# A change to a kernel

A Trainium2 kernel in raw Bass. Each change is traced through the code before it is run; then its result is given, and at the end why.

## The inputs

The reference program's inputs, by name, type and shape:

~~~text
L0_attn_hidden_states: float32 [1, 1024, 512]
L0_attn_Wq: float32 [4096, 512]
L0_attn_bq: float32 [4096]
L0_attn_Wk: float32 [1024, 512]
L0_attn_bk: float32 [1024]
L0_attn_Wv: float32 [1024, 512]
L0_attn_bv: float32 [1024]
L0_attn_Wo: float32 [512, 4096]
L0_attn_M: float32 [8, 128, 128]
L0_attn_z: float32 [8, 128]
L0_ffn_ln_w: float32 [512]
L0_ffn_gate_w: float32 [1792, 512]
L0_ffn_up_w: float32 [1792, 512]
L0_ffn_down_w: float32 [512, 1792]
L1_attn_Wqkv: float32 [512, 544]
L1_attn_Wo: float32 [512, 512]
L1_ffn_base_W: float32 [512, 512]
L1_ffn_gate_W: float32 [28, 512]
L1_ffn_lora_A: float32 [28, 8, 512]
L1_ffn_lora_B: float32 [28, 512, 8]
~~~

## The kernel

This version passes the check below. Parts that the changes do not touch are left out, as marked.

~~~python
from contextlib import ExitStack
import numpy as np
import concourse.bass as bass
from concourse import mybir
F32 = mybir.dt.float32
F32R = mybir.dt.float32r
BF16 = mybir.dt.bfloat16
U32 = mybir.dt.uint32
ALU = mybir.AluOpType
ACT = mybir.ActivationFunctionType
X = mybir.AxisListType.X
P = 128
S = 1024
HID = 512
NT = S // P
KC = HID // P
BANK = 512
LN_EPS = 1e-5
H0, D0, G0 = 8, 128, 4
DEN_EPS = 1e-6
INNER = 1792
NJ = INNER // P
RMS_EPS = 1e-5
HALF = 4
WCH = 2 * KC * P + HID
GW, UW, DW = 0, KC * P, 2 * KC * P
RAW_BUFS = 3
WBUFS = 3
WO_BUFS = 4
WSUM_BUFS = 3
HEADS_AT = (0, 2, 5, 8)
H1, D1 = 32, 16
PAIRS = H1 // 2
SCALE = float(D1) ** -0.5
STK = 64
BIAS_ROWS = 6
QHI, QLO = BIAS_ROWS, BIAS_ROWS + 2 * D1
VW = 32
S1_BUFS, S2_BUFS, P_BUFS = 3, 2, 12
LEAD, DELAY = 3, 3
EARLY_FROM = 3
NE, RANK, SCALING = 28, 8, 2.0
ER = NE * RANK
LG = NE + ER
PHASES = 4
def split12(v):
    v = np.asarray(v, np.float32)
    hi = ((v.view(np.uint32) + np.uint32(0x800)) & np.uint32(0xFFFFF000)).view(np.float32)
    return hi, (v - hi).astype(np.float32)
def constants():
# ... lines 51 to 65 left out
    return {
# ... lines 67 to 71 left out
        "c_iota": np.tile(np.arange(NE, dtype=np.float32), (P, 1)),
# ... lines 73 to 87 left out
def row_maxima_order():
    order = []
    for t in range(NT):
        items = [(t, n) for n in range(len(score_pieces(t)))]
        if t == 1 or t >= 3:
            order += items[:DELAY] + [(t - 1, len(score_pieces(t - 1)))] + items[DELAY:]
        else:
            order += items
        if t in (1, NT - 1):
            order.append((t, len(items)))
    return order
# ... lines 99 to 118 left out
    for last in left:
        slots[start[NT - 1] - LEAD][3][0].append(last)
    enter, busy, at = [], set(), 0
    for t in range(NT):
        at = max(at, (t + 1) * (t + 2) - 1 + 2)
# ... lines 124 to 128 left out
        at = max(enter[t] + 8, start[NT - 1])
        while at in busy:
# ... lines 131 to 145 left out
        for step, after, place in steps:
            slots[enter[t] + after][4][place].append((t, step))
        for step, after, place in steps3:
# ... lines 149 to 151 left out
def build(nc, A, out):
    ctx = ExitStack()
    with ctx:
        def sb(name, shape, dt=F32):
            return ctx.enter_context(nc.sbuf_tensor(name, shape, dt))
        def sem(name):
            return ctx.enter_context(nc.semaphore(name))
        def sems(name, n):
            return [sem(f"{name}{i}") for i in range(n)]
        x = sb("x", [P, NT, HID])
        nx = sb("nx", [P, 2, 2, HID])
# ... lines 163 to 190 left out
        c_at = b_at + 32 * kib + 512
        room = 158 * kib + 512
        sb("arena", [P, room // 4])
        def at(name, start, kb, shape, dt=F32):
            size = int(np.prod(shape[1:])) * mybir.dt.size(dt)
            assert start + int(kb * kib) + size <= b_at + room, (name, start + kb * kib + size - b_at - room)
            return nc.alloc_sbuf_tensor_at(name, shape, dt, offset=start + int(kb * kib))
        mt_hi = at("mt_hi", b_at, 0, [P, KC, S], F32R)
        mt_lo = at("mt_lo", b_at, 16, [P, KC, S], F32R)
        we_hi = at("we_hi", b_at, 0, [P, KC, HID + LG], F32R)
        we_lo = at("we_lo", b_at, 12, [P, KC, HID + LG], F32R)
        lb_hi = at("lb_hi", b_at, 24, [ER // 2, 2, HID], F32R)
        lb_lo = at("lb_lo", b_at, 28, [ER // 2, 2, HID], F32R)
        wq_hi = at("wq_hi", c_at, 0, [P, KC, H0 * D0], F32R)
        wq_lo = at("wq_lo", c_at, 16, [P, KC, H0 * D0], F32R)
        wo0_raw = at("wo0_raw", b_at, 0, [P, WO_BUFS, G0, HID])
        m_raw = at("m_raw", c_at, 40, [P, H0, D0])
        m_hi = at("m_hi", c_at, 44, [P, H0, D0], F32R)
        m_lo = at("m_lo", c_at, 48, [P, H0, D0], F32R)
        wsum_hi = at("wsum_hi", c_at, 32, [P, WSUM_BUFS, HID], F32R)
        wsum_lo = at("wsum_lo", c_at, 52, [P, WSUM_BUFS, HID], F32R)
        bq_b = at("bq_b", c_at, 58, [P, H0 * D0])
        z_b = at("z_b", c_at, 62, [P, H0 * D0])
        q0 = at("q0", c_at, 66, [P, H0 * D0])
        e0 = at("e0", c_at, 70, [P, H0 * D0])
        sig = at("sig", c_at, 74, [P, 2, H0 * D0])
        prod = at("prod", c_at, 82, [P, H0 * D0])
        sigt_hi = at("sigt_hi", c_at, 86, [P, H0, P], F32R)
        sigt_lo = at("sigt_lo", c_at, 90, [P, H0, P], F32R)
        mw_hi = at("mw_hi", c_at, 94, [P, H0, HID], F32R)
        mw_lo = at("mw_lo", c_at, 110, [P, H0, HID], F32R)
        wq_raw = at("wq_raw", c_at, 110, [P, KC, H0 * D0])
        mask_raw = at("mask_raw", c_at, 94, [P, 3, P])
        wf_hi = at("wf_hi", c_at, 0, [P, WBUFS, WCH], F32R)
        wf_lo = at("wf_lo", c_at, 18, [P, WBUFS, WCH], F32R)
        wf_raw = at("wf_raw", c_at, 36, [P, RAW_BUFS, WCH])
        silu = at("silu", c_at, 58, [P, 2, HALF * P])
        hid = at("hid", c_at, 62, [P, 2, HALF * P])
        hid_hi = at("hid_hi", c_at, 66, [P, 2, HALF * P], F32R)
        hid_lo = at("hid_lo", c_at, 70, [P, 2, HALF * P], F32R)
        wkv_raw = at("wkv_raw", c_at, 80, [P, KC, HID + 2 * D1])
        wkv_hi = at("wkv_hi", c_at, 89, [P, KC, HID + 2 * D1], F32R)
# ... lines 233 to 251 left out
        psum = ctx.enter_context(nc.psum_tensor("psum", [P, 8, BANK], F32))
        TR = [psum[:, b, :] for b in (6, 7, 6, 4)]
        Q0, SIGT, Y0 = psum[:, 0:2, :], psum[:, 2:4, :], [psum[:, 4, :], psum[:, 5, :]]
        GATE, UP, Y1 = psum[:, 0, :], psum[:, 1, :], psum[:, 2:6, :]
        QP, KVP, STKT = [psum[:, 0, :], psum[:, 1, :]], psum[:, 7, 0:2 * D1], [psum[:, 4, :], psum[:, 5, :]]
        S1 = [psum[:, b, :] for b in (2, 3, 7)]
        S2 = [psum[:, b, :] for b in range(4)]
        PV, BG = psum[:, 5:7, :], psum[:, 4, :]
        O3, L3 = [psum[:, b, :] for b in (0, 1, 5, 6)], [psum[:, 2, 0:LG], psum[:, 3, 0:LG]]
        HT = psum[:, 7, 0:2 * P]
        x_in = sems("x_in", NT)
        id_in, mask_in, bz_in, m_in, tab_in, lnw_in = map(sem, ("id_in", "mask_in", "bz_in", "m_in", "tab_in", "lnw_in"))
        wq_in = sems("wq_in", KC)
        wo0_in = sems("wo0_in", WO_BUFS)
        wf_in = sems("wf_in", RAW_BUFS)
        wkv_in, wo1_in, lb_in = sem("wkv_in"), sem("wo1_in"), sem("lb_in")
        we_in = sems("we_in", 2)
        pre_var, pre_rstd, nx_ready, tr_done, nt_hi_ready, nt_ready = (
            sems(n, PHASES) for n in ("pre_var", "pre_rstd", "nx_ready", "tr_done", "nt_hi_ready", "nt_ready"))
        nx_unscaled = sem("nx_unscaled")
        y_done, post_var, post_rstd, delta_ready, x_ready = (
            sems(n, PHASES) for n in ("y_done", "post_var", "post_rstd", "delta_ready", "x_ready"))
        dve_step, act_step, pool_step = sem("dve_step"), sem("act_step"), sem("pool_step")
        mask_ready = sem("mask_ready")
        wq_hi_ready, wq_ready, m_hi_ready, m_ready = map(sem, ("wq_hi_ready", "wq_ready", "m_hi_ready", "m_ready"))
        wsum_hi_ready, mw_done, mw_hi_ready, mw_ready = map(
            sem, ("wsum_hi_ready", "mw_done", "mw_hi_ready", "mw_ready"))
        q0_done, q0_ready, q0_exp, q0_relu, sig_ready, prod_ready, den_ready, sig_scaled = map(
            sem, ("q0_done", "q0_ready", "q0_exp", "q0_relu", "sig_ready", "prod_ready", "den_ready", "sig_scaled"))
        sigt_done, sigt_hi_ready, sigt_ready = map(sem, ("sigt_done", "sigt_hi_ready", "sigt_ready"))
        wf_hi_ready, wf_ready, g_done, u_done, silu_ready, hid_f_ready, hid_hi_ready, hid_ready, down_done = map(
            sem, ("wf_hi_ready", "wf_ready", "g_done", "u_done", "silu_ready", "hid_f_ready", "hid_hi_ready",
                  "hid_ready", "down_done"))
        wsum_ready, wsum_lo_ready = sems("wsum_ready", 2), sems("wsum_lo_ready", 2)
        wkv_hi_ready, wkv_ready, wo1_hi_ready, wo1_ready = map(
            sem, ("wkv_hi_ready", "wkv_ready", "wo1_hi_ready", "wo1_ready"))
        qkv_done, q_hi_ready, k_hi_ready, v_ready, qs_ready, ks_ready, pads_ready, qs_bias = map(
            sem, ("qkv_done", "q_hi_ready", "k_hi_ready", "v_ready", "qs_ready", "ks_ready", "pads_ready", "qs_bias"))
        ktr_done, kt_ready, qtr_done, qt_act, qt_dve = map(sem, ("ktr_done", "kt_ready", "qtr_done", "qt_act", "qt_dve"))
        s1_done, s1_read, shift_ready, shift_t_ready = map(sem, ("s1_done", "s1_read", "shift_ready", "shift_t_ready"))
        shift_in = sems("shift_in", 2)
        s2_done, p_ready, pv_done, o_read = map(sem, ("s2_done", "p_ready", "pv_done", "o_read"))
        bg_o, bg_o_read, bg_a, at_hi_ready, bg_a_read = map(sem, ("bg_o", "bg_o_read", "bg_a", "at_hi_ready", "bg_a_read"))
        we_hi_ready, we_ready, lb_hi_ready, lb_ready = map(sem, ("we_hi_ready", "we_ready", "lb_hi_ready", "lb_ready"))
        l3_done, gap_ready, gap_exp, hs_ready, ht_done, ht_hi_ready, ht_ready = map(
            sem, ("l3_done", "gap_ready", "gap_exp", "hs_ready", "ht_done", "ht_hi_ready", "ht_ready"))
        out_sem = sem("out_sem")
        slots, turned3_before, projected_before = attention_slots()
        pieces = [score_pieces(t) for t in range(NT)]
# ... lines 301 to 310 left out
        def s1_bank(use):
            return S1[use % (S1_BUFS if use >= s1_first else 2)]
        def s2_bank(use):
            return S2[use % (S2_BUFS if use < last_use else 4)]
        def cols(t):
            return slice(t * P, (t + 1) * P)
        def tile_transpose(p, t):
            if p in (1, 2):
                return mt_hi[:, :, cols(t)], mt_lo[:, :, cols(t)]
            if p == 3:
                return qt[:, 0:KC, cols(t)], qt[:, KC:2 * KC, cols(t)]
            return nt_hi[:, t % 2], nt_lo[:, t % 2]
        def delta_of(p, t):
            if p == 1 and t % HALF >= 2:
                return nx[:, 1, t % 2, :]
            return (delta3 if p == 3 else delta)[:, t % 2, :]
        def f32(ap):
            return ap.bitcast(F32)
        block = ctx.enter_context(nc.Block())
        @block.sync
        def _(sp):
# ... lines 332 to 334 left out
            for k in range(KC):
                sp.dma_start(wq_raw[:, k, :], A["wq"][:, k, :]).then_inc(wq_in[k], 16)
            sp.dma_start(bq_b[:], A["bq"].broadcast_to([P, H0 * D0])).then_inc(bz_in, 16)
            sp.dma_start(z_b[:], A["z"].broadcast_to([P, H0 * D0])).then_inc(bz_in, 16)
            sp.dma_start(mask_raw[:], A["c_masks"]).then_inc(mask_in, 16)
            sp.dma_start(m_raw[:], A["m"]).then_inc(m_in, 16)
            for h in range(H0):
                if 1 <= h < NT - 1:
                    sp.dma_start(x[:, h + 1, :], A["x"][0, (h + 1) * P:(h + 2) * P, :]).then_inc(x_in[h + 1], 16)
                if h >= WO_BUFS:
                    sp.wait_ge(wsum_lo_ready[h % 2], (h - WO_BUFS) // 2 + 1)
                sp.dma_start(wo0_raw[:, h % WO_BUFS], A["wo0"][h].rearrange("p (g n) -> p g n", g=G0))\
                  .then_inc(wo0_in[h % WO_BUFS], 16)
                if h == 1:
                    sp.dma_start(lnw[:], A["lnw"].broadcast_to([P, HID])).then_inc(lnw_in, 16)
            sp.dma_start(kbias[:], A["c_kbias"]).then_inc(tab_in, 16)
            sp.dma_start(w0[:], A["c_w0"]).then_inc(tab_in, 16)
            sp.dma_start(iota[:], A["c_iota"]).then_inc(tab_in, 16)
            for c in range(2 * NJ):
                if c == 0:
                    sp.wait_ge(mw_ready, H0)
                    for q in range(2):
                        sp.wait_ge(wsum_lo_ready[q], H0 // 2)
                if c >= RAW_BUFS:
                    sp.wait_ge(wf_ready, c - RAW_BUFS + 1)
                sp.dma_start(wf_raw[:, c % RAW_BUFS, :], A["wf"][c % NJ]).then_inc(wf_in[c % RAW_BUFS], 16)
                if c == 4:
                    sp.wait_ge(y_done[0], NT)
                    sp.dma_start(wkv_raw[:], A["wkv"]).then_inc(wkv_in, 16)
                    sp.dma_start(qbias[:].rearrange("p t h b -> p t (h b)"), A["c_qbias"]).then_inc(tab_in, 16)
            for t in range(NT):
                sp.wait_ge(shift_t_ready, t + 1)
# ... lines 367 to 393 left out
        def _(dve):
            steps = [0]
            def link(ins):
                steps[0] += 1
                ins.then_inc(dve_step, 1)
                dve.wait_ge(dve_step, steps[0])
            def stats(kind, i, src, ready):
                link(dve.bn_stats(bn[:, kind, i, :], src))
                link(dve.bn_aggr(mv[:, kind, i, :], bn[:, kind, i, :]))
                v = mv[:, kind, i, 1:2]
                if kind == 0 and i // NT == 1:
                    ins = dve.tensor_scalar(ve[:, kind, i:i + 1], v, 1.0 + RMS_EPS, LN_EPS * RMS_EPS, ALU.mult, ALU.add)
                else:
                    ins = dve.tensor_scalar(ve[:, kind, i:i + 1], v, LN_EPS, None, ALU.add)
                ins.then_inc(ready, 1)
            def pre_stats(p, t):
                if p == 0:
                    dve.wait_ge(x_in[t], 16)
                else:
                    dve.wait_ge(x_ready[p - 1], t + 1)
                stats(0, p * NT + t, x[:, t, :], pre_var[p])
            def pre_norm(p, t):
                i = p * NT + t
                dve.wait_ge(pre_rstd[p], t + 1)
                if t >= 2:
                    dve.wait_ge(tr_done[p], t - 1)
                dve.tensor_scalar(nx[:, int(p == 1), t % 2, :], x[:, t, :], mv[:, 0, i, 0:1], rstd[:, 0, i:i + 1],
                                  ALU.subtract, ALU.mult).then_inc(nx_unscaled if p == 1 else nx_ready[p], 1)
            def pre_lo(p, t):
                hi, lo = tile_transpose(p, t)
                dve.wait_ge(nt_hi_ready[p], t + 1)
                dve.tensor_tensor(lo, TR[p].rearrange("p (k n) -> p k n", k=KC), f32(hi), ALU.subtract)\
                   .then_inc(nt_ready[p], 1)
            def post_stats(p, t, y):
                dve.wait_ge(y_done[p], t + 1)
                stats(1, p * NT + t, y, post_var[p])
            def wq_low(k):
                dve.wait_ge(wq_hi_ready, k + 1)
                dve.tensor_tensor(wq_lo[:, k, :], wq_raw[:, k, :], f32(wq_hi[:, k, :]), ALU.subtract)\
                   .then_inc(wq_ready, 1)
            def wo_sum(h):
                dve.wait_ge(wo0_in[h % WO_BUFS], 16 * (h // WO_BUFS + 1))
                w = wo0_raw[:, h % WO_BUFS]
                link(dve.tensor_tensor(w[:, 0:2], w[:, 0:2], w[:, 2:4], ALU.add))
                dve.tensor_tensor(w[:, 0], w[:, 0], w[:, 1], ALU.add).then_inc(wsum_ready[0], 1)
            def wo_low(h):
                dve.wait_ge(wsum_hi_ready, h + 1)
                if h >= WSUM_BUFS:
                    dve.wait_ge(mw_done, h - WSUM_BUFS + 1)
                dve.tensor_tensor(wsum_lo[:, h % WSUM_BUFS], wo0_raw[:, h % WO_BUFS, 0],
                                 f32(wsum_hi[:, h % WSUM_BUFS]), ALU.subtract)\
                   .then_inc(wsum_lo_ready[0], 1)
            def mw_low(h):
                dve.wait_ge(mw_hi_ready, h + 1)
                dve.tensor_tensor(mw_lo[:, h, :], Y0[h % 2], f32(mw_hi[:, h, :]), ALU.subtract).then_inc(mw_ready, 1)
            def q_bias(t):
                dve.wait_ge(q0_done, t + 1)
                if t == 0:
                    dve.wait_ge(bz_in, 32)
                if t:
                    dve.wait_ge(q0_exp, t)
                    dve.wait_ge(q0_relu, t)
                dve.tensor_tensor(q0[:], Q0.rearrange("p a n -> p (a n)"), bq_b[:], ALU.add).then_inc(q0_ready, 1)
            def sigma(t):
                dve.wait_ge(q0_exp, t + 1)
                dve.wait_ge(q0_relu, t + 1)
                if t >= 2:
                    dve.wait_ge(sigt_done, t - 1)
                dve.scalar_tensor_tensor(sig[:, t % 2, :], e0[:], 1.0, q0[:], ALU.min, ALU.add).then_inc(sig_ready, 1)
            def denominator(t):
                dve.wait_ge(prod_ready, t + 1)
                link(dve.tensor_reduce(den[:, t, 0, :], prod[:].rearrange("p (h d) -> p h d", h=H0), X, ALU.add))
                link(dve.tensor_scalar(den[:, t, 1, :], den[:, t, 0, :], DEN_EPS, None, ALU.add))
                dve.reciprocal(den[:, t, 2, :], den[:, t, 1, :]).then_inc(den_ready, 1)
            def sig_low(t):
                dve.wait_ge(sigt_hi_ready, t + 1)
                dve.tensor_tensor(sigt_lo[:], SIGT.rearrange("p a (h n) -> p (a h) n", h=H0 // 2), f32(sigt_hi[:]),
                                  ALU.subtract).then_inc(sigt_ready, 1)
            def hidden(c):
                dve.wait_ge(silu_ready, c + 1)
                dve.wait_ge(u_done, c + 1)
                if c >= 2:
                    dve.wait_ge(hid_ready, c - 1)
                dve.tensor_tensor(hid[:, c % 2, :], silu[:, c % 2, :], UP, ALU.mult).then_inc(hid_f_ready, 1)
            def hidden_low(c):
                dve.wait_ge(hid_hi_ready, c + 1)
                dve.tensor_tensor(hid_lo[:, c % 2, :], hid[:, c % 2, :], f32(hid_hi[:, c % 2, :]), ALU.subtract)\
                   .then_inc(hid_ready, 1)
            pre_stats(0, 0)
# ... lines 483 to 490 left out
            for i in range(NT + 2):
                if i == NT + 1:
                    hidden(0)
                if 3 <= i:
                    pre_stats(1, i - 3)
                if i + 2 < NT:
                    pre_stats(0, i + 2)
                if 3 <= i:
                    pre_norm(1, i - 3)
                first, last = (HEADS_AT[i], HEADS_AT[i + 1]) if i < 3 else (0, 0)
                if i == 0:
                    wo_sum(0)
                    dve.wait_ge(mask_in, 16)
                    dve.tensor_copy(masks[:], mask_raw[:]).then_inc(mask_ready, 1)
                    wo_low(0)
                if i == 1:
                    wo_sum(4)
                    wo_low(2)
                    wo_low(4)
                if i == 2:
                    wo_low(6)
                if i < NT:
                    q_bias(i)
                for h in range(first, min(first + 2, last)):
                    mw_low(h)
                if i + 2 < NT:
                    pre_norm(0, i + 2)
                if i < NT:
                    sigma(i)
                for h in range(first + 2, last):
                    mw_low(h)
                if i == 0:
                    wo_sum(2)
                if i == 1:
                    wo_sum(6)
                if 2 <= i:
                    post_stats(0, i - 2, Y0[i % 2])
                if 3 <= i:
                    pre_lo(1, i - 3)
                if i + 2 < NT:
                    pre_lo(0, i + 2)
                if 1 <= i <= NT:
                    sig_low(i - 1)
                if i < NT:
                    denominator(i)
            def y1(t):
                return Y1[:, t % HALF, :]
# ... lines 538 to 559 left out
            def q_low(t):
                dve.wait_ge(q_hi_ready, t + 1)
                s = qs[:, t % 2, :, :]
                dve.scalar_tensor_tensor(s[:, :, QLO:QLO + D1], QP[t % 2].rearrange("p (h d) -> p h d", d=D1), SCALE,
                                         f32(s[:, :, QHI:QHI + D1]), ALU.mult, ALU.subtract).then_inc(qs_ready, 1)
            def k_low(t):
                dve.wait_ge(k_hi_ready, t + 1)
                for r in range(2):
                    ins = dve.tensor_tensor(ks[:, t % 2, r, QHI + D1:QLO], KVP[:, 0:D1],
                                            f32(ks[:, t % 2, r, QHI:QHI + D1]), ALU.subtract)
                    ins.then_inc(ks_ready, 1)
            def q_turned(t, g):
                dve.wait_ge(qtr_done, 4 * t + g + 1)
                dve.tensor_copy(qt[:, 4 * g:4 * g + 4, cols(t)],
                                STKT[g % 2].rearrange("p (j n) -> p j n", j=4)).then_inc(qt_dve, 1)
            def row_maxima(t, n):
                b = t % 2
                use = s1_use[t, n]
                if n < len(pieces[t]):
# ... lines 579 to 589 left out
                    if (t + 1) * P > BANK:
                        link(dve.tensor_tensor(wshift[:, b, 0, :], rowmax[:, b, 0, :], rowmax[:, b, 1, :], ALU.max))
                        m = wshift[:, b, 0, :]
                    link(dve.tensor_tensor(wshift[:, b, 1, :], w0[:, t, :], m, ALU.subtract))
                    w = wshift[:, b, 1, :]
                    link(dve.tensor_copy(shift[:, b, :, 0, :].bitcast(F32R), w))
                    dve.tensor_tensor(shift[:, b, :, 1, :], w, shift[:, b, :, 0, :], ALU.subtract)\
                       .then_inc(shift_ready, 1)
                else:
# ... lines 599 to 641 left out
            def gates(t):
                dve.wait_ge(l3_done, t + 1)
                l = logit[:, t % 2, :]
                link(dve.tensor_copy(l, L3[t % 2][:, 0:NE]))
                link(dve.max(top[:, t, :], l))
                dve.tensor_tensor(prob[:, t, 0:1], top[:, t, 1:2], top[:, t, 0:1], ALU.subtract).then_inc(gap_ready, 1)
                link(dve.max_index(topi[:, t, :], top[:, t, :], l))
                link(dve.tensor_copy(top[:, t, 0:2], topi[:, t, 0:2]))
                dve.wait_ge(gap_exp, t + 1)
                pr = prob[:, t, :]
                link(dve.tensor_scalar(pr[:, 2:3], pr[:, 1:2], 1.0, None, ALU.add))
                link(dve.reciprocal(pr[:, 3:4], pr[:, 2:3]))
                link(dve.tensor_scalar(pr[:, 4:5], pr[:, 3:4], SCALING, None, ALU.mult))
                link(dve.tensor_scalar(pr[:, 5:6], pr[:, 1:2], pr[:, 4:5], None, ALU.mult))
                link(dve.tensor_scalar(gate[:, t % 2, 0, :], iota[:], top[:, t, 0:1], pr[:, 4:5], ALU.is_equal, ALU.mult))
                link(dve.tensor_scalar(gate[:, t % 2, 1, :], iota[:], top[:, t, 1:2], pr[:, 5:6], ALU.is_equal, ALU.mult))
                link(dve.tensor_tensor(gate[:, t % 2, 2, :], gate[:, t % 2, 0, :], gate[:, t % 2, 1, :], ALU.add))
                if t >= 2:
                    dve.wait_ge(ht_done, t - 1)
# ... lines 661 to 664 left out
            def h_low(t):
                dve.wait_ge(ht_hi_ready, t + 1)
                dve.tensor_tensor(ht_lo[:, t % 2], HT[0:ER // 2, :].rearrange("p (c n) -> p c n", c=2),
                                  f32(ht_hi[:, t % 2]), ALU.subtract).then_inc(ht_ready, 1)
            def experts(e):
                i = e // 2
                if e % 2 == 0:
                    if i < NT:
                        gates(i)
                else:
                    if 3 <= i:
                        post_stats(3, i - 3, O3[(i - 3) % 4])
                    if 1 <= i <= NT:
                        h_low(i - 1)
# ... lines 679 to 689 left out
        def _(act):
            def split_hi(dst, src, sem_, scale=1.0):
                act.activation(dst, src, ACT.Copy, scale=scale).then_inc(sem_, 1)
            def pre_hi(p, t):
                hi, _ = tile_transpose(p, t)
                act.wait_ge(tr_done[p], t + 1)
                if p == 0 and t >= 2:
                    act.wait_ge(q0_done, t - 1)
                split_hi(hi, TR[p].rearrange("p (k n) -> p k n", k=KC), nt_hi_ready[p])
            def post_apply(p, t, y):
                i = p * NT + t
                act.wait_ge(post_rstd[p], t + 1)
                if p == 1:
                    if t >= HALF:
                        act.wait_ge(x_ready[p], t - HALF + 1)
                elif t >= 2:
                    act.wait_ge(x_ready[p], t - 1)
                act.activation(delta_of(p, t), y, ACT.Identity, bias=mv[:, 1, i, 0:1],
                               scale=rstd[:, 1, i:i + 1]).then_inc(delta_ready[p], 1)
            act.wait_ge(wq_in[0], 16)
            split_hi(wq_hi[:, 0, :], wq_raw[:, 0, :], wq_hi_ready)
            pre_hi(0, 0)
            for k in range(1, KC):
                act.wait_ge(wq_in[k], 16)
                split_hi(wq_hi[:, k, :], wq_raw[:, k, :], wq_hi_ready)
            pre_hi(0, 1)
            act.wait_ge(m_in, 16)
            split_hi(m_hi[:], m_raw[:], m_hi_ready)
            def sig_high(t):
                act.wait_ge(sigt_done, t + 1)
                if t:
                    act.wait_ge(y_done[0], t)
                split_hi(sigt_hi[:], SIGT.rearrange("p a (h n) -> p (a h) n", h=H0 // 2), sigt_hi_ready)
            def weight_hi(c):
                act.wait_ge(wf_in[c % RAW_BUFS], 16 * (c // RAW_BUFS + 1))
                if c >= WBUFS:
                    act.wait_ge(down_done, c - WBUFS + 1)
                elif c == 0:
                    act.wait_ge(q0_done, NT)
                split_hi(wf_hi[:, c % WBUFS, :], wf_raw[:, c % RAW_BUFS, :], wf_hi_ready)
            def gate_silu(c):
                act.wait_ge(g_done, c + 1)
                if c >= 2:
                    act.wait_ge(hid_f_ready, c - 1)
                act.activation(silu[:, c % 2, :], GATE, ACT.Silu).then_inc(silu_ready, 1)
            for i in range(NT + 2):
                first, last = (HEADS_AT[i], HEADS_AT[i + 1]) if i < 3 else (0, 0)
                for h in range(first, last):
                    act.wait_ge(wsum_ready[h % 2], h // 2 + 1)
                    if h >= WSUM_BUFS:
                        act.wait_ge(mw_done, h - WSUM_BUFS + 1)
                    split_hi(wsum_hi[:, h % WSUM_BUFS], wo0_raw[:, h % WO_BUFS, 0], wsum_hi_ready)
                if 1 <= i <= NT:
                    act.wait_ge(den_ready, i)
                    for h in range(H0):
                        w = slice(h * D0, (h + 1) * D0)
                        s = sig[:, (i - 1) % 2, w]
                        ins = act.activation(s, s, ACT.Copy, scale=den[:, i - 1, 2, h:h + 1])
                    ins.then_inc(sig_scaled, 1)
                def mw_high(h):
                    act.wait_ge(mw_done, h + 1)
                    split_hi(mw_hi[:, h, :], Y0[h % 2], mw_hi_ready)
                for h in range(first, min(first + 2, last)):
                    mw_high(h)
                if i < NT:
# ... lines 755 to 758 left out
                    act.activation(q0[:], q0[:], ACT.Relu).then_inc(q0_relu, 1)
                for h in range(first + 2, last):
                    mw_high(h)
                if i == NT - 1:
# ... lines 763 to 771 left out
                if 2 <= i:
                    post_apply(0, i - 2, Y0[i % 2])
                if i == NT:
                    weight_hi(1)
            for c in range(2 * NJ):
# ... lines 777 to 783 left out
                if c >= 2:
                    act.wait_ge(down_done, c - 1)
                split_hi(hid_hi[:, c % 2, :], hid[:, c % 2, :], hid_hi_ready)
                if c == 3:
                    pre_hi(1, NT - 1)
                if 8 <= c < 8 + KC:
                    act.wait_ge(wkv_in, 16)
                    split_hi(wkv_hi[:, c - 8], wkv_raw[:, c - 8], wkv_hi_ready)
                if c == NJ:
                    for t in range(HALF):
# ... lines 794 to 828 left out
            def back(t, step):
# ... lines 830 to 834 left out
                elif step == "high":
                    act.wait_ge(bg_a, t + 1)
                    if t:
                        act.wait_ge(y_done[2], t)
                    split_hi(at_hi, BG.rearrange("p (k n) -> p k n", k=KC), at_hi_ready)
                elif step == "apply":
                    post_apply(2, t, BG)
                elif step == "high3":
                    pre_hi(3, t)
            def experts(e):
# ... lines 845 to 849 left out
                else:
                    if 1 <= i <= NT:
                        t = i - 1
                        act.wait_ge(ht_done, t + 1)
                        if t >= 2:
                            act.wait_ge(y_done[3], t - 1)
                        split_hi(ht_hi[:, t % 2], HT[0:ER // 2, :].rearrange("p (c n) -> p c n", c=2), ht_hi_ready)
                    if 3 <= i:
                        post_apply(3, i - 3, O3[(i - 3) % 4])
# ... lines 859 to 875 left out
        def _(pool):
            steps = [0]
            def link(ins):
                steps[0] += 1
                ins.then_inc(pool_step, 1)
                pool.wait_ge(pool_step, steps[0])
            def power(dst, src):
                return pool.tensor_tensor(dst, src, mhalf[:], ALU.pow)
            def pre_scale(p, t):
                i = p * NT + t
                pool.wait_ge(pre_var[p], t + 1)
                power(rstd[:, 0, i:i + 1], ve[:, 0, i:i + 1]).then_inc(pre_rstd[p], 1)
            def weigh(t):
                if t == 0:
                    pool.wait_ge(lnw_in, 16)
                pool.wait_ge(nx_unscaled, t + 1)
                n = nx[:, 1, t % 2, :]
                pool.tensor_tensor(n, n, lnw[:], ALU.mult).then_inc(nx_ready[1], 1)
            def post_scale(p, t):
                i = p * NT + t
                pool.wait_ge(post_var[p], t + 1)
                link(power(rstd[:, 1, i:i + 1], ve[:, 1, i:i + 1]))
                m = mv[:, 1, i, 0:1]
                pool.tensor_scalar(m, m, rstd[:, 1, i:i + 1], -1.0, ALU.mult, ALU.mult).then_inc(post_rstd[p], 1)
            def add(p, t):
                pool.wait_ge(delta_ready[p], t + 1)
                pool.tensor_tensor(x[:, t, :], x[:, t, :], delta_of(p, t), ALU.add).then_inc(x_ready[p], 1)
            link(pool.memset(mhalf[:], -0.5))
            link(pool.memset(vals[:], 0.0))
            pool.memset(vals[:, :, D1:D1 + 1], 1.0).then_inc(pads_ready, 1)
            pre_scale(0, 0)
            pre_scale(0, 1)
            def weight_lo(c):
                pool.wait_ge(wf_hi_ready, c + 1)
                b, r = c % WBUFS, c % RAW_BUFS
                pool.tensor_tensor(wf_lo[:, b, :], wf_raw[:, r, :], f32(wf_hi[:, b, :]), ALU.subtract)\
                    .then_inc(wf_ready, 1)
            def wo_sum(h):
                pool.wait_ge(wo0_in[h % WO_BUFS], 16 * (h // WO_BUFS + 1))
                w = wo0_raw[:, h % WO_BUFS]
                link(pool.tensor_tensor(w[:, 0:2], w[:, 0:2], w[:, 2:4], ALU.add))
                pool.tensor_tensor(w[:, 0], w[:, 0], w[:, 1], ALU.add).then_inc(wsum_ready[1], 1)
            def wo_low(h):
                pool.wait_ge(wsum_hi_ready, h + 1)
                if h >= WSUM_BUFS:
                    pool.wait_ge(mw_done, h - WSUM_BUFS + 1)
                pool.tensor_tensor(wsum_lo[:, h % WSUM_BUFS], wo0_raw[:, h % WO_BUFS, 0],
                                  f32(wsum_hi[:, h % WSUM_BUFS]), ALU.subtract)\
                    .then_inc(wsum_lo_ready[1], 1)
            pool.wait_ge(m_hi_ready, 1)
            pool.tensor_tensor(m_lo[:], m_raw[:], f32(m_hi[:]), ALU.subtract).then_inc(m_ready, 1)
            for i in range(NT + 2):
                if 3 <= i:
                    pre_scale(1, i - 3)
                if i + 2 < NT:
                    pre_scale(0, i + 2)
                if 3 <= i:
                    weigh(i - 3)
                if i == 0:
                    wo_sum(1)
                    wo_low(1)
                if i == 1:
                    wo_low(3)
                    wo_sum(5)
                if i == 2:
                    wo_low(5)
                    wo_low(7)
                if i < NT:
                    pool.wait_ge(sig_ready, i + 1)
                    if i:
                        pool.wait_ge(den_ready, i)
                    pool.tensor_tensor(prod[:], sig[:, i % 2, :], z_b[:], ALU.mult).then_inc(prod_ready, 1)
                if i < 2:
                    wo_sum((3, 7)[i])
                if 2 <= i:
                    post_scale(0, i - 2)
                    add(0, i - 2)
                if NT - 1 <= i <= NT:
                    weight_lo(i - NT + 1)
            for c in range(2 * NJ):
                if c >= 2:
                    weight_lo(c)
                if c == 3:
# ... lines 959 to 964 left out
                if 0 <= c - NJ - 2 < HALF:
                    add(1, c - NJ - 2)
                if 9 <= c < 9 + KC:
                    k = c - 9
                    pool.wait_ge(wkv_hi_ready, k + 1)
                    pool.tensor_tensor(wkv_lo[:, k], wkv_raw[:, k], f32(wkv_hi[:, k]), ALU.subtract)\
                        .then_inc(wkv_ready, 1)
                if c == 9 + KC:
# ... lines 973 to 981 left out
            for t in range(NT):
# ... lines 983 to 991 left out
                if t == 0:
                    add(1, HALF)
                if t == 1:
                    for v in range(HALF + 1, NT):
                        add(1, v)
                if 1 <= t <= HALF:
                    pre_scale(2, t + HALF - 1)
# ... lines 999 to 1001 left out
            pool.wait_ge(wo1_hi_ready, 1)
            pool.tensor_tensor(wo1_lo[:], wo1_raw[:], f32(wo1_hi[:]), ALU.subtract).then_inc(wo1_ready, 1)
            def expert_weights(k):
                pool.wait_ge(we_in[k % 2], 16 * (k // 2 + 1))
                pool.tensor_copy(we_hi[:, k, :], we_raw[:, k % 2, :]).then_inc(we_hi_ready, 1)
                pool.wait_ge(we_hi_ready, k + 1)
                pool.tensor_tensor(we_lo[:, k, :], we_raw[:, k % 2, :], f32(we_hi[:, k, :]), ALU.subtract)\
                    .then_inc(we_ready, 1)
            def adapter_weights(c):
                pool.wait_ge(lb_in, 16 * (c + 1))
                pool.tensor_copy(lb_hi[:, c, :], lb_raw[:]).then_inc(lb_hi_ready, 1)
                pool.wait_ge(lb_hi_ready, c + 1)
                pool.tensor_tensor(lb_lo[:, c, :], lb_raw[:], f32(lb_hi[:, c, :]), ALU.subtract).then_inc(lb_ready, 1)
            for t, kb, p, after, steps_back, e in slots:
                for g in range(5):
                    for u, step in steps_back[g]:
                        if step == "stats":
                            post_scale(2, u)
                        elif step == "apply":
                            add(2, u)
                            if u in (1, 2, 4, 5):
                                expert_weights((1, 2, 4, 5).index(u))
# ... lines 1024 to 1029 left out
                if e is not None and e % 2 and e // 2 >= 3:
                    post_scale(3, e // 2 - 3)
                    add(3, e // 2 - 3)
        @block.tensor
        def _(pe):
            def product(dst, hi, lo, w_hi, w_lo, first, last):
                pe.matmul(dst, hi, w_hi, start=first, stop=False, skip_group_check=True)
                pe.matmul(dst, hi, w_lo, start=False, stop=False, skip_group_check=True)
                return pe.matmul(dst, lo, w_hi, start=False, stop=last, skip_group_check=True)
            def turn(dst, src):
                return pe.transpose(dst, src, ident[:])
            def pre_turn(p, t):
                pe.wait_ge(nx_ready[p], t + 1)
                if t:
                    pe.wait_ge(nt_ready[p], t)
                for k in range(KC):
                    ins = turn(TR[p][:, k * P:(k + 1) * P], nx[:, int(p == 1), t % 2, k * P:(k + 1) * P])
                ins.then_inc(tr_done[p], 1)
# ... lines 1048 to 1067 left out
            for i in range(NT + 2):
                if i < NT:
# ... lines 1070 to 1072 left out
                    for n in range(2):
                        for k in range(KC):
                            if i == 0 and n == 0:
                                pe.wait_ge(wq_ready, k + 1)
                            w = slice(n * HID, (n + 1) * HID)
                            ins = product(Q0[:, n, :], nt_hi[:, i % 2, k], nt_lo[:, i % 2, k],
                                          wq_hi[:, k, w], wq_lo[:, k, w], k == 0, k == KC - 1)
                    ins.then_inc(q0_done, 1)
                if i < 3:
                    if i == 0:
                        pe.wait_ge(m_ready, 1)
                    for h in range(HEADS_AT[i], HEADS_AT[i + 1]):
                        pe.wait_ge(wsum_lo_ready[h % 2], h // 2 + 1)
                        if h >= 2:
                            pe.wait_ge(mw_ready, h - 1)
                        product(Y0[h % 2], m_hi[:, h], m_lo[:, h], wsum_hi[:, h % WSUM_BUFS],
                                wsum_lo[:, h % WSUM_BUFS], True, True)\
                            .then_inc(mw_done, 1)
                if 2 <= i:
                    t = i - 2
                    pe.wait_ge(sigt_ready, t + 1)
                    if t == 0:
                        pe.wait_ge(mw_ready, H0)
                    if t >= 2:
                        pe.wait_ge(delta_ready[0], t - 1)
                    for h in range(H0):
                        ins = product(Y0[t % 2], sigt_hi[:, h], sigt_lo[:, h], mw_hi[:, h], mw_lo[:, h],
                                      h == 0, h == H0 - 1)
                    ins.then_inc(y_done[0], 1)
# ... lines 1102 to 1105 left out
                if 1 <= i <= NT:
# ... lines 1107 to 1110 left out
                    for h in range(H0):
                        ins = turn(SIGT[:, h // 4, (h % 4) * P:(h % 4 + 1) * P], sig[:, t % 2, h * D0:(h + 1) * D0])
                    ins.then_inc(sigt_done, 1)
                if NT <= i:
                    gate_up(i - NT, 0)
                    gate_up(i - NT, 1)
            def down(c):
# ... lines 1118 to 1120 left out
                for m in range(HALF):
                    if c == NJ:
                        pe.wait_ge(delta_ready[1], m + 1)
                    ins = product(Y1[:, m, :], hid_hi[:, c % 2, m * P:(m + 1) * P], hid_lo[:, c % 2, m * P:(m + 1) * P],
                                  wf_hi[:, b, w], wf_lo[:, b, w], j == 0, j == NJ - 1)
                    if j == NJ - 1:
# ... lines 1127 to 1169 left out
            def project(t, k, dst, w):
                return product(dst, mt_hi[:, k, cols(t)], mt_lo[:, k, cols(t)], wkv_hi[:, k, w], wkv_lo[:, k, w],
                               k == 0, k == KC - 1)
            def turn_keys(u):
                pe.wait_ge(nt_ready[2], min(NT, max(HALF, u + HALF - 1)))
                if u:
                    pe.wait_ge(kt_ready, 2 * u)
                pe.wait_ge(qs_bias, 2 * (u + 1))
                pe.wait_ge(ks_ready, 2 * (u + 1))
                turn(TR[2][:, 0:P], f32(ks[:, u % 2].rearrange("p r c -> p (r c)"))).then_inc(ktr_done, 1)
# ... lines 1180 to 1197 left out
            def early_items(t, place):
                items = early[t][place]
                if items:
                    pe.wait_ge(mask_ready, 1)
                    pe.wait_ge(delta_ready[1], NT)
                    pe.wait_ge(qt_act, 2 * (items[-1][0] + 1))
                    pe.wait_ge(qt_dve, 2 * (items[-1][0] + 1))
                for item in items:
                    s1_item(*item)
# ... lines 1207 to 1259 left out
            def values(batch, t, kb, p):
                pe.wait_ge(p_ready, 4 * batch + 4)
                if kb == 0 and p == 0 and t:
                    pe.wait_ge(o_read, t)
                for g in range(4):
                    ins = pe.matmul(PV[VW * g:VW * (g + 1), p, :], vals[:, kb, :],
                                    probs[:, (4 * batch + g) % P_BUFS, :], start=(kb == 0), stop=(kb == t),
                                    skip_group_check=True)
                ins.then_inc(pv_done, 1)
# ... lines 1269 to 1356 left out
    def hidden_major(w):
        return w.T.reshape(KC, P, w.shape[0]).transpose(1, 0, 2)
# ... lines 1359 to 1377 left out
def kernel(**inputs):
# ... lines 1379 to 1382 left out
    for name, a in {**layouts({n: np.asarray(v) for n, v in inputs.items()}), **constants()}.items():
        a = np.ascontiguousarray(a)
        arrays[f"in_{name}"] = a
        aps[name] = nc.dram_tensor(f"in_{name}", a.shape, mybir.dt.from_np(a.dtype), kind="ExternalInput").ap()
    out = nc.dram_tensor("out_0", (1, S, HID), F32, kind="ExternalOutput").ap()
# ... lines 1388 to 1391 left out
~~~

## The check

Each version is built for the chip and then run in the instruction-level simulator with its race detector on. The run must end, and the outputs must be finite and agree with the reference within bounds. A version can fail by a data race, a semaphore race, a deadlock, NaN or inf, wrong values, a read of memory that it has not written, or a refusal by the build. The simulator fills memory that was never written with NaN and refuses most reads of bytes that still belong to an earlier tile.

## Change 1, to the kernel above

~~~diff
--- before.py
+++ after.py
@@ -27,7 +27,6 @@
 RAW_BUFS = 3
 WBUFS = 3
 WO_BUFS = 4
-WSUM_BUFS = 3
 HEADS_AT = (0, 2, 5, 8)
 H1, D1 = 32, 16
 PAIRS = H1 // 2
@@ -205,10 +204,6 @@
         wq_lo = at("wq_lo", c_at, 16, [P, KC, H0 * D0], F32R)
         wo0_raw = at("wo0_raw", b_at, 0, [P, WO_BUFS, G0, HID])
         m_raw = at("m_raw", c_at, 40, [P, H0, D0])
-        m_hi = at("m_hi", c_at, 44, [P, H0, D0], F32R)
-        m_lo = at("m_lo", c_at, 48, [P, H0, D0], F32R)
-        wsum_hi = at("wsum_hi", c_at, 32, [P, WSUM_BUFS, HID], F32R)
-        wsum_lo = at("wsum_lo", c_at, 52, [P, WSUM_BUFS, HID], F32R)
         bq_b = at("bq_b", c_at, 58, [P, H0 * D0])
         z_b = at("z_b", c_at, 62, [P, H0 * D0])
         q0 = at("q0", c_at, 66, [P, H0 * D0])
@@ -220,7 +215,7 @@
         mw_hi = at("mw_hi", c_at, 94, [P, H0, HID], F32R)
         mw_lo = at("mw_lo", c_at, 110, [P, H0, HID], F32R)
         wq_raw = at("wq_raw", c_at, 110, [P, KC, H0 * D0])
-        mask_raw = at("mask_raw", c_at, 94, [P, 3, P])
+        mask_raw = at("mask_raw", c_at, 54, [P, 3, P])
         wf_hi = at("wf_hi", c_at, 0, [P, WBUFS, WCH], F32R)
         wf_lo = at("wf_lo", c_at, 18, [P, WBUFS, WCH], F32R)
         wf_raw = at("wf_raw", c_at, 36, [P, RAW_BUFS, WCH])
@@ -273,16 +268,14 @@
             sems(n, PHASES) for n in ("y_done", "post_var", "post_rstd", "delta_ready", "x_ready"))
         dve_step, act_step, pool_step = sem("dve_step"), sem("act_step"), sem("pool_step")
         mask_ready = sem("mask_ready")
-        wq_hi_ready, wq_ready, m_hi_ready, m_ready = map(sem, ("wq_hi_ready", "wq_ready", "m_hi_ready", "m_ready"))
-        wsum_hi_ready, mw_done, mw_hi_ready, mw_ready = map(
-            sem, ("wsum_hi_ready", "mw_done", "mw_hi_ready", "mw_ready"))
+        wq_hi_ready, wq_ready = map(sem, ("wq_hi_ready", "wq_ready"))
+        mw_done, mw_hi_ready, mw_ready = map(sem, ("mw_done", "mw_hi_ready", "mw_ready"))
         q0_done, q0_ready, q0_exp, q0_relu, sig_ready, prod_ready, den_ready, sig_scaled = map(
             sem, ("q0_done", "q0_ready", "q0_exp", "q0_relu", "sig_ready", "prod_ready", "den_ready", "sig_scaled"))
         sigt_done, sigt_hi_ready, sigt_ready = map(sem, ("sigt_done", "sigt_hi_ready", "sigt_ready"))
         wf_hi_ready, wf_ready, g_done, u_done, silu_ready, hid_f_ready, hid_hi_ready, hid_ready, down_done = map(
             sem, ("wf_hi_ready", "wf_ready", "g_done", "u_done", "silu_ready", "hid_f_ready", "hid_hi_ready",
                   "hid_ready", "down_done"))
-        wsum_ready, wsum_lo_ready = sems("wsum_ready", 2), sems("wsum_lo_ready", 2)
         wkv_hi_ready, wkv_ready, wo1_hi_ready, wo1_ready = map(
             sem, ("wkv_hi_ready", "wkv_ready", "wo1_hi_ready", "wo1_ready"))
         qkv_done, q_hi_ready, k_hi_ready, v_ready, qs_ready, ks_ready, pads_ready, qs_bias = map(
@@ -342,7 +335,7 @@
                 if 1 <= h < NT - 1:
                     sp.dma_start(x[:, h + 1, :], A["x"][0, (h + 1) * P:(h + 2) * P, :]).then_inc(x_in[h + 1], 16)
                 if h >= WO_BUFS:
-                    sp.wait_ge(wsum_lo_ready[h % 2], (h - WO_BUFS) // 2 + 1)
+                    sp.wait_ge(mw_done, h - WO_BUFS + 1)
                 sp.dma_start(wo0_raw[:, h % WO_BUFS], A["wo0"][h].rearrange("p (g n) -> p g n", g=G0))\
                   .then_inc(wo0_in[h % WO_BUFS], 16)
                 if h == 1:
@@ -353,8 +346,6 @@
             for c in range(2 * NJ):
                 if c == 0:
                     sp.wait_ge(mw_ready, H0)
-                    for q in range(2):
-                        sp.wait_ge(wsum_lo_ready[q], H0 // 2)
                 if c >= RAW_BUFS:
                     sp.wait_ge(wf_ready, c - RAW_BUFS + 1)
                 sp.dma_start(wf_raw[:, c % RAW_BUFS, :], A["wf"][c % NJ]).then_inc(wf_in[c % RAW_BUFS], 16)
@@ -431,18 +422,6 @@
                 dve.wait_ge(wq_hi_ready, k + 1)
                 dve.tensor_tensor(wq_lo[:, k, :], wq_raw[:, k, :], f32(wq_hi[:, k, :]), ALU.subtract)\
                    .then_inc(wq_ready, 1)
-            def wo_sum(h):
-                dve.wait_ge(wo0_in[h % WO_BUFS], 16 * (h // WO_BUFS + 1))
-                w = wo0_raw[:, h % WO_BUFS]
-                link(dve.tensor_tensor(w[:, 0:2], w[:, 0:2], w[:, 2:4], ALU.add))
-                dve.tensor_tensor(w[:, 0], w[:, 0], w[:, 1], ALU.add).then_inc(wsum_ready[0], 1)
-            def wo_low(h):
-                dve.wait_ge(wsum_hi_ready, h + 1)
-                if h >= WSUM_BUFS:
-                    dve.wait_ge(mw_done, h - WSUM_BUFS + 1)
-                dve.tensor_tensor(wsum_lo[:, h % WSUM_BUFS], wo0_raw[:, h % WO_BUFS, 0],
-                                 f32(wsum_hi[:, h % WSUM_BUFS]), ALU.subtract)\
-                   .then_inc(wsum_lo_ready[0], 1)
             def mw_low(h):
                 dve.wait_ge(mw_hi_ready, h + 1)
                 dve.tensor_tensor(mw_lo[:, h, :], Y0[h % 2], f32(mw_hi[:, h, :]), ALU.subtract).then_inc(mw_ready, 1)
@@ -499,16 +478,8 @@
                     pre_norm(1, i - 3)
                 first, last = (HEADS_AT[i], HEADS_AT[i + 1]) if i < 3 else (0, 0)
                 if i == 0:
-                    wo_sum(0)
                     dve.wait_ge(mask_in, 16)
                     dve.tensor_copy(masks[:], mask_raw[:]).then_inc(mask_ready, 1)
-                    wo_low(0)
-                if i == 1:
-                    wo_sum(4)
-                    wo_low(2)
-                    wo_low(4)
-                if i == 2:
-                    wo_low(6)
                 if i < NT:
                     q_bias(i)
                 for h in range(first, min(first + 2, last)):
@@ -519,10 +490,6 @@
                     sigma(i)
                 for h in range(first + 2, last):
                     mw_low(h)
-                if i == 0:
-                    wo_sum(2)
-                if i == 1:
-                    wo_sum(6)
                 if 2 <= i:
                     post_stats(0, i - 2, Y0[i % 2])
                 if 3 <= i:
@@ -713,8 +680,6 @@
                 act.wait_ge(wq_in[k], 16)
                 split_hi(wq_hi[:, k, :], wq_raw[:, k, :], wq_hi_ready)
             pre_hi(0, 1)
-            act.wait_ge(m_in, 16)
-            split_hi(m_hi[:], m_raw[:], m_hi_ready)
             def sig_high(t):
                 act.wait_ge(sigt_done, t + 1)
                 if t:
@@ -734,11 +699,6 @@
                 act.activation(silu[:, c % 2, :], GATE, ACT.Silu).then_inc(silu_ready, 1)
             for i in range(NT + 2):
                 first, last = (HEADS_AT[i], HEADS_AT[i + 1]) if i < 3 else (0, 0)
-                for h in range(first, last):
-                    act.wait_ge(wsum_ready[h % 2], h // 2 + 1)
-                    if h >= WSUM_BUFS:
-                        act.wait_ge(mw_done, h - WSUM_BUFS + 1)
-                    split_hi(wsum_hi[:, h % WSUM_BUFS], wo0_raw[:, h % WO_BUFS, 0], wsum_hi_ready)
                 if 1 <= i <= NT:
                     act.wait_ge(den_ready, i)
                     for h in range(H0):
@@ -910,20 +870,6 @@
                 b, r = c % WBUFS, c % RAW_BUFS
                 pool.tensor_tensor(wf_lo[:, b, :], wf_raw[:, r, :], f32(wf_hi[:, b, :]), ALU.subtract)\
                     .then_inc(wf_ready, 1)
-            def wo_sum(h):
-                pool.wait_ge(wo0_in[h % WO_BUFS], 16 * (h // WO_BUFS + 1))
-                w = wo0_raw[:, h % WO_BUFS]
-                link(pool.tensor_tensor(w[:, 0:2], w[:, 0:2], w[:, 2:4], ALU.add))
-                pool.tensor_tensor(w[:, 0], w[:, 0], w[:, 1], ALU.add).then_inc(wsum_ready[1], 1)
-            def wo_low(h):
-                pool.wait_ge(wsum_hi_ready, h + 1)
-                if h >= WSUM_BUFS:
-                    pool.wait_ge(mw_done, h - WSUM_BUFS + 1)
-                pool.tensor_tensor(wsum_lo[:, h % WSUM_BUFS], wo0_raw[:, h % WO_BUFS, 0],
-                                  f32(wsum_hi[:, h % WSUM_BUFS]), ALU.subtract)\
-                    .then_inc(wsum_lo_ready[1], 1)
-            pool.wait_ge(m_hi_ready, 1)
-            pool.tensor_tensor(m_lo[:], m_raw[:], f32(m_hi[:]), ALU.subtract).then_inc(m_ready, 1)
             for i in range(NT + 2):
                 if 3 <= i:
                     pre_scale(1, i - 3)
@@ -931,22 +877,11 @@
                     pre_scale(0, i + 2)
                 if 3 <= i:
                     weigh(i - 3)
-                if i == 0:
-                    wo_sum(1)
-                    wo_low(1)
-                if i == 1:
-                    wo_low(3)
-                    wo_sum(5)
-                if i == 2:
-                    wo_low(5)
-                    wo_low(7)
                 if i < NT:
                     pool.wait_ge(sig_ready, i + 1)
                     if i:
                         pool.wait_ge(den_ready, i)
                     pool.tensor_tensor(prod[:], sig[:, i % 2, :], z_b[:], ALU.mult).then_inc(prod_ready, 1)
-                if i < 2:
-                    wo_sum((3, 7)[i])
                 if 2 <= i:
                     post_scale(0, i - 2)
                     add(0, i - 2)
@@ -1080,14 +1015,15 @@
                     ins.then_inc(q0_done, 1)
                 if i < 3:
                     if i == 0:
-                        pe.wait_ge(m_ready, 1)
+                        pe.wait_ge(m_in, 16)
                     for h in range(HEADS_AT[i], HEADS_AT[i + 1]):
-                        pe.wait_ge(wsum_lo_ready[h % 2], h // 2 + 1)
+                        pe.wait_ge(wo0_in[h % WO_BUFS], 16 * (h // WO_BUFS + 1))
                         if h >= 2:
                             pe.wait_ge(mw_ready, h - 1)
-                        product(Y0[h % 2], m_hi[:, h], m_lo[:, h], wsum_hi[:, h % WSUM_BUFS],
-                                wsum_lo[:, h % WSUM_BUFS], True, True)\
-                            .then_inc(mw_done, 1)
+                        for g in range(G0):
+                            ins = pe.matmul(Y0[h % 2], m_raw[:, h], wo0_raw[:, h % WO_BUFS, g],
+                                            start=(g == 0), stop=(g == G0 - 1), skip_group_check=True)
+                        ins.then_inc(mw_done, 1)
                 if 2 <= i:
                     t = i - 2
                     pe.wait_ge(sigt_ready, t + 1)
~~~

### Trace

1. Hunks in order.
   - The constant `WSUM_BUFS` goes.
   - SBUF names `m_hi`, `m_lo`, `wsum_hi` and `wsum_lo` go. `mask_raw` moves from 94 to 54 KiB above `c_at`.
   - Semaphores `m_hi_ready`, `m_ready`, `wsum_hi_ready`, `wsum_ready` and `wsum_lo_ready` go.
   - SP: reuse of a `wo0_raw` slot waits on `mw_done`. The `wsum_lo_ready` waits before the first `wf_raw` load go.
   - DVE: `wo_sum` and `wo_low` go, with their calls at i = 0, 1, 2.
   - ACT: the split of `m_raw` and the per-head split into `wsum_hi` go.
   - Pool: the `m_lo` subtract, `wo_sum` and `wo_low` go, with their calls.
   - PE: heads wait on `m_in` and `wo0_in`, then run four fp32 matmuls from `m_raw` and `wo0_raw` into `Y0[h % 2]`.

2. New place of `mask_raw`. Its size is 3*128*4 = 1536 bytes, so it spans 54 to 55.5 KiB. `WCH` is 2*512 + 512 = 1536 elements, 6 KiB, so three `wf_raw` buffers at 36 end exactly at 54. `bq_b` begins at 58, and `m_raw` is 40 to 44. The only printed tensor there before was `wsum_lo` (52 to 58), which is removed. Could an unprinted tensor of lines 233 to 251 lie there? Those lines are left out, so this stays open, but the mask copy occurs on DVE at i = 0, before `q_bias(0)`, and later phases depend on that DVE stream. `dve.wait_ge(mask_in, 16)` still precedes the read.

3. Who orders `mw_hi` (94 to 110) now? Earlier the mask shared that range and `wo_low(0)` after the mask copy supplied the order. That link is gone, but so is the overlap, so ACT may write `mw_hi[:, 0]` without knowing about the mask.

4. `mw_lo` (110 to 126) still overlies `wq_raw`. DVE writes it after `mw_hi_ready`. ACT raises that after `mw_done`, and PE reaches the heads of i = 0 after `pe.wait_ge(wq_ready, k + 1)` up to 4. Each `wq_ready` follows the DVE read and the ACT split of that chunk. None of these waits was removed.

5. Operands of the new matmul. `m_raw[:, h]` is [128, 128] fp32 and `wo0_raw[:, slot, g]` is [128, 512] fp32, both in SBUF. The output `Y0` is [128, 512] fp32 in one 2 KiB bank, 4 or 5. The moving maximum of 512 holds for all dtypes in the Trainium skill's "TensorE: Matmul & The Clock Gate". Both operands are plain F32, so there is no mixture with F32R, and no separate weight load is written. The operands fit.

6. Value. The old path computed m.T @ (w0+w1+w2+w3) with split high and low parts. The new one sums m.T @ wg over g = 0..3, with `start=(g == 0)`. The first clears the written bits and overwrites, and the other three accumulate over the same columns and partitions. The contraction is the same 128 partitions, and fp32 operands need no low part. The only difference is rounding. Does another group interrupt the bank? The four are adjacent on PE, and the other bank serves the other parity.

7. PSUM reuse. Head 2 waits `mw_ready` >= 1, which means `mw_low(0)` has read bank 4 after ACT's `mw_high(0)`. Head 4 waits 3, and head 7 waits 6, where head 5 is the last reader of bank 5. At t = 0, `pe.wait_ge(mw_ready, H0)` holds y back from bank 4 until all eight are read. `mw_done` rides on the g = 3 matmul, and MATMULs complete in program order, so all four are finished.

8. Reads of `wo0_raw`. Head 0 waits `wo0_in[0]` >= 16, head 3 waits `wo0_in[3]` >= 16, head 4 waits `wo0_in[0]` >= 32, and head 7 waits `wo0_in[3]` >= 32. SP writes slot 0 for h = 4 after `mw_done` >= 1, slot 1 for h = 5 after 2, and slot 3 for h = 7 after 4. Each count includes the last reader of that slot. Can the second load's increments meet the wait for 16? The second DMA is issued only after PE passed that wait and finished head h - 4, so no two DMAs share a semaphore in flight. DVE and Pool no longer wait on these semaphores at all.

9. Is there a cycle through SP? At h = 4, SP has issued x tile 5 before waiting for `mw_done` 1. PE gets that from head 0, which needs `m_in`, slot 0 and the q0 work of i = 0. All those loads precede h = 4. At h = 5, x tile 6 comes first, then a wait for 2, met by head 1 in i = 0. x tile 7 follows with h = 6, whose wait is 3. h = 7 waits 4.
   Heads 2, 3 and 4 run in i = 1. Head 2 needs `mw_low(0)`, at i = 0 on DVE, and head 4 needs `mw_low(2)`. ACT performs `mw_high(2)` after `den_ready` 1, which DVE raises at the end of i = 0 from Pool's `prod_ready`. DVE then does `q_bias(1)`, whose `q0_done` 2 PE issues before head 2. `mw_low(4)` follows `sigma(1)`, whose exp and relu ACT issues before `mw_high(4)`. Head 7 needs its load after head 3, already done. DVE wants x tile 6 only at i = 4. The chain advances everywhere.

10. Overwrite of `wo0_raw` (32 KiB from `b_at`, 4*4*512*4 = 32768 bytes) by `mt_hi` and `mt_lo`. PE, not DVE or Pool, is the last reader now. ACT's `mw_high(7)` at i = 2 waits `mw_done` 8, before any phase-1 tile. DVE's `mw_low(7)` waits `mw_hi_ready` 8 before `pre_lo(1, 0)` at i = 3. Both writers thus follow every PE read.

11. Overwrite of `m_raw` (40 to 44) by `wf_raw` (36 to 54). SP waits `mw_ready` >= 8 at c = 0, which follows all heads by PE, ACT and DVE. The removed `wsum_lo_ready` waits guarded reads of `wo0_raw` by `wo_low` that no longer exist. `wf_lo` (18 to 36) covers `wq_lo` and the freed 32 to 36 range. Its writer Pool waits on `wf_hi_ready`, which ACT gives after `q0_done` 8.

12. Did a removed link supply another engine's order? On DVE, `pre_stats(0, 2)` now meets the mask copy, which touches different bytes. On Pool, the memsets now meet `prod`, whose input is guarded by `sig_ready` and whose reuse by `den_ready`; `z_b` is known through `sig_ready`, since `q_bias(0)` waited `bz_in` >= 32. On ACT, `pre_hi(0, 1)` now meets `mw_high(0)`, guarded by `mw_done`. The step counters are counted where they are used, so fewer links leave matching values.

13. Leftover uses of deleted names: none in the printed code after the change. The unprinted lines around 1070 and 1102 cannot be checked. No printed fault was found. The riskiest new access is PE reading `wo0_raw` while SP refills it, closed by `sp.wait_ge(mw_done, h - WO_BUFS + 1)`. The later overwrite by `mt_hi` is closed by `act.wait_ge(mw_done, h + 1)`. The version is expected to finish with right values.

Verdict before the run: it passes the check (chance of passing: 91 in 100).

### Result

The version passed the check. It also gave the right result on a Trainium2 chip.

## Why change 1 passed

A near version failed with a data race:

~~~text
RaceCondition: Single-core race (core 0)
WRITE(mw_hi_67) without proper synchronization with prior op READ(mask_raw_70) which is DVE instruction #18, but this WRITE is only synchronized with DVE instructions through #13.
Prior Instruction I-296 : DVE TensorCopy wait:S[mask_in]>=16 out=[dt.bfloat16@masks_set:[[384, 128], [1, 384]]] in=[dt.float32@mask_raw_70_set:[[384, 128], [1, 384]]]  update:S[mask_ready]++1
Current Instruction I-2219 : ACT Activation wait:S[mw_done]>=1 out=[dt.float32r@mw_hi_67_set:[[4096, 128], [1, 512]]] in=[dt.float32@psum_set+2048:[[4096, 128], [1, 512]], 0, 1, 0] func=ActivationFunctionType.Copy  update:S[mw_hi_ready]++1
~~~

From that version to this one:

~~~diff
--- before.py
+++ after.py
@@ -216,5 +216,5 @@
         mw_lo = at("mw_lo", c_at, 110, [P, H0, HID], F32R)
         wq_raw = at("wq_raw", c_at, 110, [P, KC, H0 * D0])
-        mask_raw = at("mask_raw", c_at, 94, [P, 3, P])
+        mask_raw = at("mask_raw", c_at, 54, [P, 3, P])
         wf_hi = at("wf_hi", c_at, 0, [P, WBUFS, WCH], F32R)
         wf_lo = at("wf_lo", c_at, 18, [P, WBUFS, WCH], F32R)
~~~

The place most easily broken is the mask staging buffer. The old path ordered it by accident: DVE ran `wo_low(0)` after the mask copy, PE waited on `wsum_lo_ready`, and ACT's `mw_high(0)` waited on `mw_done`. The change removes that chain. PE now waits only on `m_in`, `wo0_in` and the earlier q0 waits, none of which follows the mask copy.

The near version has `mask_raw` at 94 KiB, the start of `mw_hi`. Its first 1536 bytes per partition are shared with `mw_hi[:, 0]`. The message names the pair: ACT's write I-2219 waits `mw_done` >= 1 but knows DVE only through #13, while the mask read I-296 is DVE #18.

Here `mask_raw = at("mask_raw", c_at, 54, [P, 3, P])` puts it at 54 to 55.5 KiB, above `wf_raw` (36 to 54) and below `bq_b` (58), in bytes freed by `wsum_lo`. No order with `mw_hi` is then needed. The rule comes from the message: a write needs a wait that covers every earlier read of the same bytes by another engine.

The new reader of `wo0_raw`, PE, is covered against its refill by `sp.wait_ge(mw_done, h - WO_BUFS + 1)`. The increment rides on the last of four matmuls, and the Trainium skill's TensorE page states that matmuls complete in program order.

The trace in hindsight. The forecast was right. Steps 2 and 3 decided it: the lost `wo_low(0)` order and the moved buffer match the near failure.
Step 11 is false in "guarded reads of `wo0_raw` by `wo_low`": the two waits at c = 0 guarded `wsum_hi` and `wsum_lo`, which `wf_raw` overlaps at 36 to 38 and 52 to 54; `wo0_raw` ends below `c_at`.
Step 11 is false in "covers `wq_lo`": `wf_lo` starts at 18, so it covers 18 to 32 only; `wf_hi` takes 16 to 18.
Step 12 is false in "the memsets now meet `prod`": `pre_scale(0, 0)`, `pre_scale(0, 1)` and `pre_scale(0, 2)` stand between.
The pass shows that the left-out lines of steps 2 and 13 hold no fault that the check reports.

To carry over. When a change removes a stage whose semaphore also ordered an unrelated read before a later write to overlaid bytes, list each alias in the address map and find for each a remaining wait, or a new address that no longer overlaps.
